# A change to a kernel

A Trainium2 kernel in raw Bass. Each change is traced through the code before it is run; then its result is given, and at the end why.

## The inputs

From the reference program:

~~~python
kernel_name = 'mk_pixart_seq_d4_seqx_r8_5ee1e1'
~~~

The reference program's inputs, by name, type and shape:

~~~text
x: float32 [16, 128, 128]
cond_1024: float32 [16, 128]
ctx_1024: float32 [16, 77, 128]
mask_BxS2_bf1: bool [16, 77]
mask_SxS_bk0: bool [128, 128]
L0_xcond_W_mod: float32 [128, 768]
L0_xcond_b_mod: float32 [768]
L0_xcond_W_qkv: float32 [128, 384]
L0_xcond_b_qkv: float32 [384]
L0_xcond_W_proj: float32 [128, 128]
L0_xcond_b_proj: float32 [128]
L0_xcond_W_qc: float32 [128, 128]
L0_xcond_b_qc: float32 [128]
L0_xcond_W_kvc: float32 [128, 256]
L0_xcond_b_kvc: float32 [256]
L0_xcond_W_cproj: float32 [128, 128]
L0_xcond_b_cproj: float32 [128]
L0_xcond_W_mlp1: float32 [128, 512]
L0_xcond_b_mlp1: float32 [512]
L0_xcond_W_mlp2: float32 [512, 128]
L0_xcond_b_mlp2: float32 [128]
L1_xcond_adaln_w: float32 [128, 768]
L1_xcond_adaln_b: float32 [768]
L1_xcond_qkv_w: float32 [128, 384]
L1_xcond_qkv_b: float32 [384]
L1_xcond_sa_proj_w: float32 [128, 128]
L1_xcond_sa_proj_b: float32 [128]
L1_xcond_q_w: float32 [128, 128]
L1_xcond_q_b: float32 [128]
L1_xcond_kv_w: float32 [128, 256]
L1_xcond_kv_b: float32 [256]
L1_xcond_ca_proj_w: float32 [128, 128]
L1_xcond_ca_proj_b: float32 [128]
L1_xcond_fc1_w: float32 [128, 512]
L1_xcond_fc1_b: float32 [512]
L1_xcond_fc2_w: float32 [512, 128]
L1_xcond_fc2_b: float32 [128]
L2_xcond_ln1_w: float32 [256, 128]
L2_xcond_ln1_b: float32 [256]
L2_xcond_ln2_w: float32 [256, 128]
L2_xcond_ln2_b: float32 [256]
L2_xcond_ln3_w: float32 [256, 128]
L2_xcond_ln3_b: float32 [256]
L2_xcond_qkv_w: float32 [384, 128]
L2_xcond_sa_out_w: float32 [128, 128]
L2_xcond_q_w: float32 [128, 128]
L2_xcond_k_w: float32 [128, 128]
L2_xcond_v_w: float32 [128, 128]
L2_xcond_ca_out_w: float32 [128, 128]
L2_xcond_ffn_w1: float32 [512, 128]
L2_xcond_ffn_b1: float32 [512]
L2_xcond_ffn_w2: float32 [128, 512]
L2_xcond_ffn_b2: float32 [128]
L3_xcond_adaLN_W: float32 [128, 1152]
L3_xcond_adaLN_b: float32 [1152]
L3_xcond_norm1_w: float32 [128]
L3_xcond_qkv_W: float32 [128, 384]
L3_xcond_attn_out_W: float32 [128, 128]
L3_xcond_normc_w: float32 [128]
L3_xcond_cq_W: float32 [128, 128]
L3_xcond_ck_W: float32 [128, 128]
L3_xcond_cv_W: float32 [128, 128]
L3_xcond_co_W: float32 [128, 128]
L3_xcond_norm2_w: float32 [128]
L3_xcond_mlp_W1: float32 [128, 512]
L3_xcond_mlp_b1: float32 [512]
L3_xcond_mlp_W2: float32 [512, 128]
L3_xcond_mlp_b2: float32 [128]
~~~

## The kernel

This version passes the check below. Parts that the changes do not touch are left out, as marked.

~~~python
from contextlib import ExitStack
import numpy as np
import concourse.bass as bass
from concourse import mybir
ALU = mybir.AluOpType
ACT = mybir.ActivationFunctionType
AX = mybir.AxisListType
F32 = mybir.dt.float32
BF16 = mybir.dt.bfloat16
U8 = mybir.dt.uint8
B, N, D = 16, 128, 128
H, HD = 16, 8
C = 77
FF = 512
NC = FF // D
GB = 2
GROUPS = B // GB
TOK = GB * N
HG = 4
NHG = H // HG
PARTS = 3
STACK = (3, 2, 1)
LOADS = 32 * len(STACK)
VT, VW = 6, 32
# ... lines 25 to 29 left out
SELF, CROSS, MLP = range(3)
# ... lines 31 to 35 left out
PHASES = [
    phase(SELF, 0, mod=0, gate=0, bias=0, qk=0),
    phase(CROSS, 0, bias=1, qk=2),
    phase(MLP, 0, mod=1, gate=1, bias=2, gelu="tanh"),
    phase(SELF, 1, mod=2, gate=2, bias=3, qk=4),
    phase(CROSS, 1, bias=4, qk=6),
    phase(MLP, 1, mod=3, gate=3, bias=5, gelu="tanh"),
    phase(SELF, 2, mod=4, rope=0, eps=1),
    phase(CROSS, 2, mod=5, rope=1, eps=1),
    phase(MLP, 2, mod=6, bias=6, eps=1, gelu="erf"),
    phase(SELF, 3, mod=7, gate=4, rope=2, mask=True, eps=1),
    phase(CROSS, 3, mod=8, gate=5, mask=True, eps=1),
    phase(MLP, 3, mod=9, gate=6, bias=7, eps=1, gelu="tanh"),
]
NMOD, NGATE, NBIAS, NLAYER, NROPE = 10, 7, 8, 4, 3
# ... lines 51 to 59 left out
class Unit:
    def __init__(self, p, i, parity):
        self.p, self.i, self.par = p, i, parity
        self.kind, self.layer = p["kind"], p["layer"]
        self.T = N if self.kind == SELF else C
        self.attends = self.kind != MLP
    def n(self, sort="unit"):
        return self.p[sort + "0"] + self.i
    def seq(self, b=0):
        return GB * self.i + b
def static(n):
# ... lines 71 to 89 stand in the diff
          smask, cmask, cmask_t, ident, identb, jmask4, sel, ropec, ropes, out):
    with ExitStack() as ctx:
        def sb(name, shape, dt=F32):
            return ctx.enter_context(nc.sbuf_tensor(name, shape, dt))
        X = sb("X", [N, B, D])
        W = sb("W", [D, NLAYER, WEND])
        WR = sb("WR", [D, NROPE, 2, D])
        SCL = sb("SCL", [D, NMOD, B])
        SHF = sb("SHF", [D, NMOD, B])
        CTXT = sb("CTXT", [D, B * C])
        CTXN = sb("CTXN", [D, B * C])
        COLB = sb("COLB", [D, 8])
        ROWB = sb("ROWB", [N, NBIAS, D])
        ROWV = sb("ROWV", [N, 8, VC])
        MLPB = sb("MLPB", [D, NLAYER, NC])
        ID = sb("ID", [N, N])
        IDB = sb("IDB", [N, N], BF16)
        J4 = sb("J4", [N, HG])
        SEL = sb("SEL", [N, GB * NHG, N], BF16)
        RC = sb("RC", [D, NROPE, 2 * TOK])
        RS = sb("RS", [D, NROPE, 2 * TOK])
        SM = sb("SM", [N, N], BF16)
        CM = sb("CM", [N, B, C], BF16)
# ... lines 113 to 119 stand in the diff
        HELD = sb("HELD", [N, 1])
        MV = sb("MV", [N, GB, 2])
        VE = sb("VE", [N, GB])
        RSTD = sb("RSTD", [N, GB])
        XNT = sb("XNT", [D, 2, TOK])
        GATE = sb("GATE", [N, 2, GB, D])
        CG = sb("CG", [D, 2, GB * C])
        CMG = sb("CMG", [N, 2, GB, C], BF16)
        CMTG = sb("CMTG", [C, 2, GB])
        WORK = sb("WORK", [D, 4, 2 * TOK])
        QKT, T1, T2, R1 = [WORK[:, k, :] for k in range(4)]
        PT = sb("PT", [D, PARTS, 2 * TOK], BF16)
        QH = sb("QH", [N, 2, H, TOK], BF16)
        KH = sb("KH", [N, 2, H * TOK], BF16)
        VX = sb("VX", [N, 2, GB, VC])
        VXC = sb("VXC", [N, 2, GB, VC])
        MX = sb("MX", [N, GB * H])
        MHL = sb("MHL", [N, 2, N // 2], BF16)
        MBD = sb("MBD", [N, 2, HG, N], BF16)
# ... lines 139 to 141 left out
        OSB = sb("OSB", [N // 2, GB, 2 * N])
        RDEN = sb("RDEN", [N, H])
        OQ = sb("OQ", [N, GB, D])
        OT = sb("OT", [D, GB, N])
        YT = sb("YT", [N, 2, GB, D])
        CRAW = PR[:, 0, :].rearrange("p (b d) -> p b d", b=B)
        MODW = PR[:, 1, :]
        GATEW = HT[:, :, :, :].rearrange("p u c t -> p (u c t)")[:, 0:NGATE * D]
        G = WORK[0:B, :, :].rearrange("p a t -> p (a t)")[:, 0:2 * NGATE * D].rearrange("p (a c) -> p a c", a=2)
        CS = sb("CS", [D, 2, B])
# ... lines 152 to 160 left out
        SC = ctx.enter_context(nc.psum_tensor("SC", [N, 4, 512], F32))
        POA = ctx.enter_context(nc.psum_tensor("POA", [N, 512], F32))
        POB = ctx.enter_context(nc.psum_tensor("POB", [N, 512], F32))
        TP = ctx.enter_context(nc.psum_tensor("TP", [N, 2, 512], F32))
        TR, PY = TP[:, 0, :], TP[:, 1, :]
        PYOT = PY[:, 2 * D:3 * D]
        PYM = PY[:, 3 * D:3 * D + N // 2].bitcast(BF16)
        flat = TP[:, :, :].rearrange("p a c -> p (a c)")
        own_a = flat[:, 0:3 * (N + HD)].rearrange("p (i s) -> p i s", s=N + HD)[:, :, 0:N]\
            .rearrange("p i (t c) -> p i t c", c=VW)[:, :, :, 0:HD]
        own_b = flat[:, 3 * N:3 * N + 2 * (N // 2 + HD)].rearrange("p (i s) -> p i s", s=N // 2 + HD)[:, :, 0:N // 2]\
# ... lines 172 to 178 stand in the diff
                 "s_psum mx_ready neg_hi neg_ready m_psum mbd_ready st_psum p_ready o_psum oa_ready ob_ready "
                 "tr_psum rden_ready oq_ready ot_psum ot_ready y_psum yt_ready gated x_ready h_psum h_ready").split()
        S = {k: ctx.enter_context(nc.semaphore("s_" + k)) for k in names}
        x_in = [ctx.enter_context(nc.semaphore(f"s_x_in{i}")) for i in range(4)]
        w_in = [ctx.enter_context(nc.semaphore(f"s_w_in{i}")) for i in range(NLAYER)]
        block = ctx.enter_context(nc.Block())
        NCONST, NSMALL = 6, 9
        def wait(eng, name, value):
            if not isinstance(value, int) or value > 0:
                eng.wait_ge(S[name], value)
        def wl(layer, at, width=D):
# ... lines 190 to 192 left out
        def width(u):
            return TOK + GB * u.T
# ... lines 195 to 197 left out
        def _(sp):
# ... lines 199 to 209 left out
            def ahead(*values):
                return [v if isinstance(v, int) else sp.to_reg(v) for v in values]
            def stack(u):
                a = u.n("att")
                loaded, split, left, used = ahead(LOADS * a, a + 1, 32 * (a + 1), 4 * (a - 1))
                wait(sp, "qk_in", loaded)
                wait(sp, "part3", split)
                wait(sp, "st_psum", used)
                sp.dma_start(q_dram[u.par].rearrange("x r t -> r x t"), PT[:, :, 0:TOK]).then_inc(S["parts_out"], 16)
                sp.dma_start(k_dram(u)[u.par].rearrange("x r t -> r x t"), PT[:, :, TOK:width(u)])\
                  .then_inc(S["parts_out"], 16)
                wait(sp, "parts_out", left)
                row = 0
                for part, n in enumerate(STACK):
                    sp.dma_start(QH[row:row + HD * n, u.par, :, :].rearrange("r h t -> r (h t)"),
                                 q_dram[u.par, 0:n].rearrange("x (d h) t -> (x d) (h t)", d=HD)).then_inc(S["qk_in"], 16)
                    sp.dma_start(KH[row:row + HD * n, u.par, 0:H * GB * u.T],
                                 k_dram(u)[u.par, part].rearrange("(d h) t -> d (h t)", d=HD)
                                 .unsqueeze(0).to_broadcast([n, HD, H * GB * u.T])).then_inc(S["qk_in"], 16)
# ... lines 229 to 250 stand in the diff
            sp.dma_start(WR[:, :, :, :], wrot).then_inc(S["wrot_in"], 16)
            sp.dma_start(CTXT[:, :], ctx_t).then_inc(S["ctxt_in"], 16)
            alone(unit, -1)
            run(sp, unit)
            sp.wait_ge(S["out_done"], 16 * GROUPS)
        @block.scalar
        def _(act):
            for dst, src in ((ID[:, :], ident), (IDB[:, :], identb), (J4[:, :], jmask4),
                             (SEL[:, :, :], sel), (RC[:, :, :], ropec), (RS[:, :, :], ropes)):
                act.dma_start(dst, src).then_inc(S["const_in"], 16)
# ... lines 261 to 267 left out
            act.dma_start(MU8[0:C, N:N + B], cmask_t).then_inc(S["small_in"], 16)
            act.dma_start(CM8[:, :], cmask).then_inc(S["small_in"], 16)
            act.dma_start(GATEW, gatew).then_inc(S["gatew_in"], 16)
            act.dma_start(G[:, 0, :], gateb.partition_broadcast(B)).then_inc(S["gatew_in"], 16)
            act.wait_ge(S["cond_in"], 16)
            act.activation(CT[:, 0, :], CS[:, 1, :], ACT.Exp, scale=-1.0).then_inc(S["silu_exp"], 1)
            for part in range(2):
                if part:
                    act.wait_ge(S["mod_psum"], 1)
                act.dma_start(MODW[:, 0:NMOD * D], modw[:, part * NMOD * D:(part + 1) * NMOD * D])\
                   .then_inc(S["mods_in"], 16)
            act.wait_ge(S["ct_psum"], 1)
            with act.Fori(0, GROUPS) as i:
# ... lines 281 to 296 stand in the diff
                if u.p["rope"] is not None:
                    wait(act, "rotated", u.n("rope") + 1)
                    act.activation(PT[:, 0, 0:end], QKT[:, 0:end], ACT.Copy).then_inc(S["part1"], 1)
                    return
                wait(act, "qk_psum", a + 1)
                if u.p["qk"] is None:
                    act.activation(PT[:, 0, 0:end], POB[:, 0:end], ACT.Copy).then_inc(S["part1"], 1)
                    return
                for k, (lo, hi) in enumerate(((0, TOK), (TOK, end))):
                    c = u.p["qk"] + k
                    last = act.activation(PT[:, 0, lo:hi], POB[:, lo:hi], ACT.Identity, bias=COLB[:, c:c + 1])
                last.then_inc(S["part1"], 1)
            def second_part(u):
                a, end = u.n("att"), width(u)
                wait(act, "rest1", a + 1)
                act.activation(PT[:, 1, 0:end], R1[:, 0:end], ACT.Copy).then_inc(S["part2"], 1)
            def transposed(u, b):
                wait(act, "ot_psum", 2 * u.n("att") + b + 1)
                act.activation(OT[:, b, :], PYOT, ACT.Copy).then_inc(S["ot_ready"], 1)
            def probabilities(u, k):
                b, pr = divmod(k, 2)
                more = {}
                if u.p["mask"] and u.kind == CROSS:
                    more = dict(bias=CMTG[:, u.par, b:b + 1])
                wait(act, "st_psum", 4 * u.n("att") + k + 1)
                act.activation(PR[0:u.T, b, pr * 1024:pr * 1024 + 1024], SC[0:u.T, 2:4, :],
                               ACT.Exp, **more).then_inc(S["p_ready"], 1)
            def outputs(u, b):
                wait(act, "o_psum", 2 * u.n("att") + b + 1)
                act.activation(OSA[:, b, :], POA[:, 0:3 * N], ACT.Copy).then_inc(S["oa_ready"], 1)
            def hidden(u):
                f = ACT.Gelu if u.p["gelu"] == "erf" else ACT.Gelu_apprx_tanh
                for c in range(NC):
# ... lines 330 to 336 stand in the diff
                if now:
# ... lines 338 to 381 stand in the diff
            pool.memset(QH[:, :, :, :], 0.0).then_inc(S["const_set"], 1)
            pool.memset(KH[:, :, :], 0.0).then_inc(S["const_set"], 1)
            pool.memset(VXC[:, :, :, :], 0.0).then_inc(S["const_set"], 1)
# ... lines 385 to 404 stand in the diff
                pool.tensor_tensor(PT[:, 2, 0:end], R1[:, 0:end], PT[:, 1, 0:end], ALU.subtract)\
                    .then_inc(S["part3"], 1)
            def masks(u):
                wait(pool, "p_ready", 4 * (u.n("att") - 1))
                hold()
                pool.tensor_copy(CMG[:, u.par, :, :], CM[:, bass.ds(u.seq(), GB), :]).then_inc(S["cm_ready"], 1)
                pool.tensor_copy(CMTG[:, u.par, :], CMT[:, bass.ds(u.seq(), GB)]).then_inc(S["cm_ready"], 1)
            def add(u):
                mine = bass.ds(u.seq(), GB)
                wait(pool, "yt_ready", u.n() + 1)
                if u.p["gate"] is not None:
                    wait(pool, "gate_in", 16 * (u.n("gated") + 1))
                    pool.tensor_tensor(YT[:, u.par, :, :], YT[:, u.par, :, :], GATE[:, u.par, :, :], ALU.mult)\
# ... lines 418 to 432 stand in the diff
                pool.wait_ge(w_in[layer], 16)
                for at in (WQ, CQ):
                    pool.tensor_scalar(wl(layer, at), wl(layer, at), SCALE, None, ALU.mult)\
                        .then_inc(S["wq_scaled"], 1)
            pool.wait_ge(S["wrot_in"], 16)
            for k in range(NROPE):
                pool.tensor_scalar(WR[:, k, 0, :], WR[:, k, 0, :], SCALE, None, ALU.mult)\
                    .then_inc(S["wq_scaled"], 1)
            pool.wait_ge(S["ct_ready"], GROUPS)
            pool.wait_ge(S["ctxt_in"], 16)
            pool.wait_ge(S["mask_ready"], 3)
            run(pool, unit)
        @block.vector
        def _(dve):
            dve.wait_ge(S["silu_exp"], 1)
            dve.tensor_scalar(CT[:, 1, :], CT[:, 0, :], 1.0, None, ALU.add).then_inc(S["silu_step"], 1)
            dve.wait_ge(S["silu_step"], 1)
            dve.reciprocal(CT[:, 2, :], CT[:, 1, :]).then_inc(S["silu_step"], 1)
            dve.wait_ge(S["silu_step"], 2)
            dve.tensor_tensor(CS[:, 0, :], CS[:, 1, :], CT[:, 2, :], ALU.mult).then_inc(S["cond_ready"], 1)
            dve.wait_ge(S["small_in"], 16 * NSMALL)
            dve.wait_ge(S["const_set"], 5)
            for dst, src in ((SM[:, :], MU8[:, 0:N]), (CMT[:, :], MU8[0:C, N:N + B]),
                             (CM[0:1, :, :], CM8[:, :].rearrange("p (b c) -> p b c", b=B))):
                dve.tensor_scalar(dst, src, -1.0, BIG, ALU.add, ALU.mult).then_inc(S["mask_ready"], 1)
            for part, dst in ((0, SCL), (1, SHF)):
                dve.wait_ge(S["mod_psum"], part + 1)
                dve.tensor_tensor(dst[:, :, :],
                                  PY[:, part * 256:part * 256 + NMOD * B].rearrange("p (s b) -> p s b", b=B),
                                  MODB[:, part * NMOD:(part + 1) * NMOD].unsqueeze(2).to_broadcast([D, NMOD, B]),
                                  ALU.add).then_inc(S["mod_step"], 1)
            dve.wait_ge(S["mod_step"], 1)
            dve.tensor_scalar(SCL[:, :, :], SCL[:, :, :], 1.0, None, ALU.add).then_inc(S["mod_step"], 1)
# ... lines 466 to 471 stand in the diff
                dve.tensor_tensor(G[:, 1, lo:hi], SC[0:B, k, 0:hi - lo], G[:, 0, lo:hi], ALU.add)\
                   .then_inc(S["g_ready"], 1)
            for k in (0, 2, 4, 6):
                dve.tensor_scalar(COLB[:, k:k + 1], COLB[:, k:k + 1], SCALE, None, ALU.mult).then_inc(S["mask_ready"], 1)
            dve.wait_ge(S["ctx_in"], 16)
            with dve.Fori(0, GROUPS) as i:
                for b in range(GB):
                    stats = dve.bn_stats(ST[0:C, b, :], CRAW[0:C, bass.ds(GB * i + b, 1), :])
                stats.then_inc(S["cstats"], 1)
                dve.wait_ge(S["cstats"], i + 1)
                dve.tensor_copy(HOLD[0:C, :], ST[0:C, 0, 0:1])
                for b in range(GB):
                    moments = dve.bn_aggr(MV[0:C, b, :], ST[0:C, b, :])
                moments.then_inc(S["cmoments"], 1)
                dve.wait_ge(S["crstd"], i + 1)
                dve.wait_ge(S["ct_psum"], i)
                for b in range(GB):
                    norm = dve.tensor_scalar(XN[0:C, b, :], CRAW[0:C, bass.ds(GB * i + b, 1), :], MV[0:C, b, 0:1],
                                             RSTD[0:C, b:b + 1], ALU.subtract, ALU.mult)
                norm.then_inc(S["cn_ready"], 1)
# ... lines 492 to 499 stand in the diff
                wait(dve, "ln_stats", n + 1)
                dve.tensor_copy(HOLD[:, :], ST[:, 0, 0:1])
                for b in range(GB):
                    ins = dve.bn_aggr(MV[:, b, :], ST[:, b, :])
                ins.then_inc(S["ln_moments"], 1)
            def normalise(u):
                n = u.n()
                wait(dve, "rstd_ready", n + 1)
                wait(dve, "xnt_psum", n)
                for b in range(GB):
                    ins = dve.tensor_scalar(XN[:, b, :], X[:, bass.ds(u.seq(b), 1), :], MV[:, b, 0:1],
                                            RSTD[:, b:b + 1], ALU.subtract, ALU.mult)
                ins.then_inc(S["xn_ready"], 1)
# ... lines 513 to 519 stand in the diff
                else:
                    row = ROWB[:, u.p["bias"]:u.p["bias"] + 1, :].to_broadcast([N, GB, D])
                    dve.tensor_tensor(YT[:, u.par, :, :], y, row, ALU.add).then_inc(S["yt_ready"], 1)
            def v_tiles(u):
                a = u.n("att")
                wait(dve, "v_psum", a + 1)
                dst = VX if u.kind == SELF else VXC
                k = u.p["att0"] // GROUPS
                dve.tensor_tensor(dst[0:u.T, u.par, :, :], POA[0:u.T, 0:GB * VC].rearrange("p (b c) -> p b c", b=GB),
                                  ROWV[0:u.T, k:k + 1, :].to_broadcast([u.T, GB, VC]), ALU.add)\
                   .then_inc(S["v_ready"], 1)
            def rotated(u):
                a, end = u.n("att"), width(u)
# ... lines 533 to 544 left out
                if u.p["qk"] is None:
                    src = POB if u.p["rope"] is None else QKT
# ... lines 547 to 549 left out
                for k, (lo, hi) in enumerate(((0, TOK), (TOK, end))):
                    c = u.p["qk"] + k
                    last = dve.scalar_tensor_tensor(out=R1[:, lo:hi], in0=POB[:, lo:hi], scalar=COLB[:, c:c + 1],
                                                    in1=PT[:, 0, lo:hi], op0=ALU.add, op1=ALU.subtract)
                last.then_inc(S["rest1"], 1)
            def maxima(u, k):
                wait(dve, "s_psum", 4 * u.n("att") + k + 1)
                bank = SC[:, 0:2, 0:HG * u.T].rearrange("p g (h k) -> p g h k", h=HG)
                dve.tensor_reduce(MX[:, 8 * k:8 * k + 8].rearrange("p (g h) -> p g h", g=2), bank, AX.X, ALU.max)\
                   .then_inc(S["mx_ready"], 1)
            def divide(u, b):
# ... lines 561 to 567 left out
                dve.tensor_tensor(OQ[:, b, 96:128].rearrange("p (i t d) -> p i t d", i=2, t=2), own_b,
                                  RDEN[:, 12:16].rearrange("p (i t) -> p i t", i=2).unsqueeze(3)
                                  .to_broadcast([N, 2, 2, HD]), ALU.mult).then_inc(S["oq_ready"], 1)
            def outputs(u, b):
                wait(dve, "o_psum", 2 * u.n("att") + b + 1)
                dve.tensor_copy(OSB[:, b, :], POB[0:N // 2, 0:2 * N]).then_inc(S["ob_ready"], 1)
            def negated(u):
                a = u.n("att")
                wait(dve, "mx_ready", 4 * (a + 1))
                dve.tensor_scalar(MHL[:, 0, 0:GB * H], MX[:, :], -1.0, None, ALU.mult).then_inc(S["neg_hi"], 1)
                wait(dve, "neg_hi", a + 1)
                dve.scalar_tensor_tensor(out=MHL[:, 1, 0:GB * H], in0=MX[:, :], scalar=-1.0, in1=MHL[:, 0, 0:GB * H],
                                         op0=ALU.mult, op1=ALU.subtract).then_inc(S["neg_ready"], 1)
            def spread(u):
                a = u.n("att")
# ... lines 583 to 615 stand in the diff
                if now:
                    outputs(u, 1)
                if soon:
                    spread(nxt)
            dve.wait_ge(S["const_in"], 16 * NCONST)
            dve.wait_ge(S["const_set"], 10)
# ... lines 622 to 627 stand in the diff
        @block.tensor
        def _(pe):
            def mm(o, l, r, start=True, stop=True, **more):
                return pe.matmul(o, l, r, start=start, stop=stop, **more)
            pe.wait_ge(S["cond_ready"], 1)
            for part in range(2):
                pe.wait_ge(S["mods_in"], 16 * (part + 1))
                for k in range(NMOD):
                    at = part * 256 + k * B
                    last = mm(PY[:, at:at + B], MODW[:, k * D:k * D + D], CS[:, 0 if k < 4 else 1, :])
                last.then_inc(S["mod_psum"], 1)
                pe.wait_ge(S["mod_step"], part + 1)
            pe.wait_ge(S["gatew_in"], 32)
            mm(SC[0:B, 0, 0:4 * D], CS[:, 0, :], GATEW[:, 0:4 * D]).then_inc(S["g_psum"], 1)
            mm(SC[0:B, 1, 0:3 * D], CS[:, 1, :], GATEW[:, 4 * D:7 * D]).then_inc(S["g_psum"], 1)
            pe.wait_ge(S["const_in"], 16 * NCONST)
            with pe.Fori(0, GROUPS) as i:
                pe.wait_ge(S["cn_ready"], i + 1)
                pe.wait_ge(S["ct_ready"], i)
                for b in range(GB):
                    last = pe.transpose(TR[:, b * C:b * C + C], XN[0:C, b, :], ID[0:C, 0:C])
                last.then_inc(S["ct_psum"], 1)
            pe.wait_ge(S["ct_ready"], GROUPS)
            pe.wait_ge(S["g_ready"], 2)
            pe.wait_ge(S["const_set"], 10)
            def normed(u):
                wait(pe, "xnt_ready", GB * u.n())
                wait(pe, "xn_ready", u.n() + 1)
                for b in range(GB):
                    last = pe.transpose(TR[:, b * N:b * N + N], XN[:, b, :], ID[:, :])
                last.then_inc(S["xnt_psum"], 1)
            def source(u):
# ... lines 660 to 680 stand in the diff
                    mm(TR[:, 0:TOK], WR[:, u.p["rope"], 0, :], x)
                    last = mm(TR[:, TOK:end], WR[:, u.p["rope"], 1, :], src)
                last.then_inc(S["qk_psum"], 1)
            def keys(u, h, b):
                k = KH[:, u.par, 0:H * GB * u.T].rearrange("p (h t) -> p h t", h=H)
                return k[:, h, b * u.T:b * u.T + u.T]
            def scores(u, k):
                b, a = k // 2, u.n("att")
# ... lines 689 to 694 left out
                for bank in range(2):
# ... lines 696 to 703 left out
                    for j in range(HG):
                        last = mm(whole[:, j, :], QH[:, u.par, HG * g + j, b * N:b * N + N], keys(u, HG * g + j, b),
                                  start=not masked, skip_group_check=masked)
                last.then_inc(S["s_psum"], 1)
            def shifted(u, k):
                b, pr = divmod(k, 2)
                a = u.n("att")
                wait(pe, "p_ready", 4 * a + k)
                masked = u.p["mask"] and u.kind == SELF
                for bank in range(2):
                    g = 2 * pr + bank
                    dst = SC[0:u.T, 2 + bank, :].rearrange("p (h q) -> p h q", h=HG)
                    if masked:
                        mm(dst, SM[:, :], IDB[:, :].unsqueeze(1).to_broadcast([N, HG, N]), stop=False,
                           skip_group_check=True)
                    else:
                        mm(dst, SEL[:, NHG * b + g, 0:u.T], MBD[:, u.par, :, :], stop=False, skip_group_check=True)
                    for j in range(HG):
                        last = mm(dst[:, j, :], keys(u, HG * g + j, b), QH[:, u.par, HG * g + j, b * N:b * N + N],
                                  start=False, stop=not masked, skip_group_check=True)
                    if masked:
                        last = mm(dst, SEL[:, NHG * b + g, 0:u.T], MBD[:, u.par, :, :], start=False, skip_group_check=True)
                last.then_inc(S["st_psum"], 1)
            def values(u, b):
                wait(pe, "p_ready", 4 * u.n("att") + 2 * b + 2)
                v = (VX if u.kind == SELF else VXC)[:, u.par, b, :]
                for t, heads in enumerate(TILE_HEADS):
                    bank, row = (POA, t) if t < 4 else (POB, t - 4)
                    n = len(heads) * N
                    last = mm(bank[VW * row:VW * row + VW, 0:n], v[:, VW * t:VW * t + VW],
                              PR[:, b, heads[0] * N:heads[0] * N + n])
                last.then_inc(S["o_psum"], 1)
            def to_rows(u, b):
                k = 2 * u.n("att") + b
                wait(pe, "oa_ready", k + 1)
                wait(pe, "ob_ready", k + 1)
                for i in range(3):
                    pe.transpose(TR[:, i * N:i * N + N], OSA[:, b, i * N:i * N + N], ID[:, :])
                for i in range(2):
                    at = 3 * N + i * N // 2
                    last = pe.transpose(TR[:, at:at + N // 2], OSB[:, b, i * N:i * N + N], ID[0:N // 2, 0:N // 2])
                last.then_inc(S["tr_psum"], 1)
# ... lines 746 to 748 left out
            def project_out(u, b):
                wait(pe, "ot_ready", 2 * u.n("att") + b + 1)
                last = mm(PY[:, b * D:b * D + D], OT[:, b, :], wl(u.layer, weights(u)[3]))
                if b == GB - 1:
                    last.then_inc(S["y_psum"], 1)
            def hidden(u, chunks):
                for c in chunks:
                    wait(pe, "h_ready", NC * (u.n("mlp") - 1) + c + 1)
                    mm(SC[:, c, 0:TOK], wl(u.layer, W1 + c * D), XNT[:, u.par, :]).then_inc(S["h_psum"], 1)
            def mlp_out(u):
                wait(pe, "h_ready", NC * (u.n("mlp") + 1))
                wait(pe, "yt_ready", u.n())
                for b in range(GB):
                    for c in range(NC):
# ... lines 763 to 822 stand in the diff
                    wait(pe, "oa_ready", 2 * u.n("att") + 1)
                    wait(pe, "ob_ready", 2 * u.n("att") + 1)
                    values(u, 1)
                if soon:
                    wait(pe, "neg_ready", nxt.n("att") + 1)
# ... lines 828 to 835 stand in the diff
def kernel(**inputs):
    import ml_dtypes
    import concourse.bacc as bacc
    from concourse.bass_utils import run_bass_kernel_spmd
    t = {k: np.asarray(v) for k, v in inputs.items()}
# ... lines 841 to 855 left out
    def layer(q, k, v, o, cq, ck, cv, co, w1, w2):
# ... lines 857 to 872 left out
    scale = [(a["W_mod"], a["b_mod"], 1), (a["W_mod"], a["b_mod"], 4), (b["adaln_w"], b["adaln_b"], 1),
# ... lines 874 to 892 left out
    row = np.arange(N)
# ... lines 894 to 897 left out
    width = row // H
# ... lines 899 to 902 left out
    pos[1, :TOK] = np.tile(tok, GB)
    pos[1, TOK:TOK + GB * C] = np.tile(np.arange(C), GB)
# ... lines 905 to 924 left out
~~~

## The check

Each version is built for the chip and then run in the instruction-level simulator with its race detector on. The run must end, and the outputs must be finite and agree with the reference within bounds. A version can fail by a data race, a semaphore race, a deadlock, NaN or inf, wrong values, a read of memory that it has not written, or a refusal by the build. The simulator fills memory that was never written with NaN and refuses most reads of bytes that still belong to an earlier tile. The race detector takes semaphore waits and drains, with what follows from them, as order. Queue order serves between TensorE's matmuls and transposes, except in the row-tile case below; on another engine it does not order a compute instruction's write after an earlier compute instruction's read, whatever the distance. It also counts as data races, when nothing orders them, two engines on one PSUM bank and 32-partition quadrant, reads included; two matmuls from different row tiles of one tiling mode into one bank and quadrant; and two Pool instructions in which different Q7 cores both read or both write the same 16 partitions, the cores being counted from each operand's start partition. A wait on an engine's compute instruction covers its earlier compute instructions. Most reads of SBUF or PSUM bytes last written under another tensor's name are refused, padding included.

## Change 1, to the kernel above

~~~diff
--- before.py
+++ after.py
@@ -71,19 +71,32 @@
     if 0 <= n < GROUPS * len(PHASES):
         return Unit(PHASES[n // GROUPS], n % GROUPS, n % 2)
     return None
+class Rows:
+    def __init__(self, n, i, parity):
+        self.number, self.i, self.par = n, i, parity
+    def n(self):
+        return self.number
+    def seq(self, b=0):
+        return GB * self.i + b
 def alone(unit, n):
-    unit(*[static(m) for m in (n - 1, n, n + 1, n + 2)])
+    last = n + 3 < GROUPS * len(PHASES)
+    unit(*[static(m) for m in (n - 1, n, n + 1, n + 2)], Rows(n + 3, (n + 3) % GROUPS, (n + 3) % 2) if last else None)
 def run(eng, unit):
     for k, p in enumerate(PHASES):
         first = GROUPS * k
+        if p is PHASES[-1]:
+            for n in range(first, first + GROUPS + 1):
+                alone(unit, n)
+            return
         alone(unit, first)
         alone(unit, first + 1)
         with eng.Fori(1, GROUPS // 2 - 1) as pair:
             for odd in range(2):
-                unit(*[Unit(p, pair * 2 + (odd + m), (odd + m) % 2) for m in (-1, 0, 1, 2)])
+                third = pair * 2 + (odd + 3)
+                unit(*[Unit(p, pair * 2 + (odd + m), (odd + m) % 2) for m in (-1, 0, 1, 2)],
+                     Rows(third + first, third % GROUPS if odd else third, (odd + 3) % 2))
         alone(unit, first + GROUPS - 2)
         alone(unit, first + GROUPS - 1)
-    alone(unit, GROUPS * len(PHASES))
 VC = VT * VW
 WQ, WK, WV, WO, CQ, CK, CV, CO, W1, W2, WEND = np.cumsum([0, D, D, VC, D, D, D, VC, D, FF, FF]).tolist()
 def build(nc, x, cond_t, ctx_tok, ctx_t, w, wrot, modw, modb, gatew, gateb, normw, colb, rowb, rowv, mlpb,
@@ -113,7 +126,9 @@
         CMT = sb("CMT", [C, B])
         ONE = sb("ONE", [N, N], BF16)
         NHALF = sb("NHALF", [N, GB])
-        EPS = sb("EPS", [N, 2, GB])
+        EPS = sb("EPS", [N, len(PHASES) * GROUPS * GB])
+        LSC = sb("LSC", [D, len(PHASES), B])
+        LSH = sb("LSH", [D, len(PHASES), B])
         XN = sb("XN", [N, GB, D])
         ST = sb("STAT", [N, GB, 6])
         HOLD = sb("HOLD", [N, 1])
@@ -172,7 +187,7 @@
             .rearrange("p i (t c) -> p i t c", c=VW)[:, :, :, 0:HD]
         sums = TR.rearrange("p (n c) -> p n c", c=VW)[:, :, ONE_AT]
         names = ("cond_in mods_in gatew_in small_in ctx_in ctxt_in const_in wrot_in gate_out gate_in out_done "
-                 "silu_exp silu_step cond_ready mod_psum mod_step mods_ready g_psum g_ready mask_ready const_set "
+                 "silu_exp silu_step cond_ready mod_psum mod_step mods_ready lset ls_ready g_psum g_ready mask_ready const_set "
                  "wq_scaled cstats cmoments cvar crstd cn_ready ct_psum ct_ready "
                  "ln_stats ln_moments var_eps rstd_ready xn_ready xnt_psum xnt_ready cg_ready cm_ready "
                  "qk_psum v_psum rope_parts rotated part1 rest1 part2 part3 parts_out qk_in v_ready "
@@ -229,22 +244,23 @@
                     row += HD * n
             def gates(u):
                 if u.p["gate"] is not None:
-                    used, last = ahead(u.n() - 1, 16 * u.n("gated"))
+                    used, last = ahead(u.n() - 1 + GROUPS, 16 * u.n("gated"))
                     wait(sp, "x_ready", used)
                     wait(sp, "gate_in", last)
                     at = u.p["gate"] * D
                     sp.dma_start(GATE[:, u.par, :, :],
                                  gate_dram[bass.ds(u.seq(), GB), at:at + D].partition_broadcast(N))\
                       .then_inc(S["gate_in"], 16)
-            def unit(prev, u, nxt, nxt2):
+            def unit(prev, u, nxt, nxt2, rows):
                 if nxt2 and nxt2.attends:
                     stack(nxt2)
                 if nxt:
                     gates(nxt)
                 if prev and prev.p is PHASES[-1]:
-                    wait(sp, "x_ready", *ahead(prev.n() + 1))
+                    wait(sp, "x_ready", *ahead(prev.n() + 1 + GROUPS))
                     sp.dma_start(out[bass.ds(prev.seq(), GB)].rearrange("b t d -> t b d"),
                                  X[:, bass.ds(prev.seq(), GB), :]).then_inc(S["out_done"], 16)
+            alone(unit, -3)
             alone(unit, -2)
             for layer in range(1, NLAYER):
                 sp.dma_start(W[:, layer, :], w[layer]).then_inc(w_in[layer], 16)
@@ -281,16 +297,13 @@
                 act.wait_ge(S["ct_psum"], i + 1)
                 act.activation(CTXN[:, bass.ds(GB * C * i, GB * C)], TR[:, 0:GB * C], ACT.Copy)\
                    .then_inc(S["ct_ready"], 1)
+            scales, shifts = [t[:, :, :].rearrange("p k b -> p (k b)") for t in (LSC, LSH)]
             def normed(u):
                 wait(act, "xnt_psum", u.n() + 1)
-                m = u.p["mod"]
-                if m is None:
-                    act.activation(XNT[:, u.par, :], TR[:, 0:TOK], ACT.Copy).then_inc(S["xnt_ready"], GB)
-                    return
-                for b in range(GB):
-                    s = bass.ds(u.seq(b), 1)
+                for b in range(GB):
+                    row = bass.ds(GB * u.n() + b, 1)
                     act.activation(XNT[:, u.par, b * N:b * N + N], TR[:, b * N:b * N + N], ACT.Identity,
-                                   bias=SHF[:, m, s], scale=SCL[:, m, s]).then_inc(S["xnt_ready"], 1)
+                                   bias=shifts[:, row], scale=scales[:, row]).then_inc(S["xnt_ready"], 1)
             def first_part(u):
                 a, end = u.n("att"), width(u)
                 wait(act, "parts_out", 32 * a)
@@ -330,7 +343,7 @@
                     wait(act, "h_psum", NC * u.n("mlp") + c + 1)
                     act.activation(HT[:, u.par, c, :], SC[:, c, 0:TOK], f,
                                    bias=MLPB[:, u.layer, c:c + 1]).then_inc(S["h_ready"], 1)
-            def unit(prev, u, nxt, nxt2):
+            def unit(prev, u, nxt, nxt2, rows):
                 late = prev and prev.attends
                 now = u and u.attends
                 ahead = nxt2 and nxt2.attends
@@ -338,44 +351,53 @@
                     if u.p["mask"] and u.kind == CROSS:
                         wait(act, "cm_ready", 2 * (u.i + 1))
                     probabilities(u, 0)
+                if ahead:
+                    first_part(nxt2)
                 if late:
                     transposed(prev, 0)
-                if nxt2:
-                    normed(nxt2)
                 if now:
                     probabilities(u, 1)
                 if ahead:
-                    first_part(nxt2)
                     second_part(nxt2)
                 if now:
                     probabilities(u, 2)
                 if late:
                     transposed(prev, 1)
                 if now:
+                    outputs(u, 0)
                     probabilities(u, 3)
-                if now:
-                    outputs(u, 0)
+                if rows:
+                    normed(rows)
+                if now:
                     outputs(u, 1)
                 if nxt and not nxt.attends:
                     hidden(nxt)
-            act.wait_ge(S["mods_ready"], 1)
+            act.wait_ge(S["ls_ready"], 6)
             act.wait_ge(S["const_in"], 16 * NCONST)
             act.wait_ge(S["mask_ready"], 7)
             act.wait_ge(S["gate_out"], 16)
+            alone(unit, -3)
             alone(unit, -2)
             alone(unit, -1)
             run(act, unit)
         @block.gpsimd
         def _(pool):
             def hold():
-                pool.tensor_tensor(HELD[:, :], NHALF[:, 0:1], NHALF[:, 0:1], ALU.mult)
+                return pool.tensor_tensor(HELD[:, :], NHALF[:, 0:1], NHALF[:, 0:1], ALU.mult)
             pool.memset(NHALF[:, :], -0.5).then_inc(S["const_set"], 1)
-            pool.memset(EPS[:, 0, :], 1e-6).then_inc(S["const_set"], 1)
-            pool.memset(EPS[:, 1, :], 1e-5).then_inc(S["const_set"], 1)
+            per = GROUPS * GB
+            fine = [p["eps"] for p in PHASES].index(1) * per
+            pool.memset(EPS[:, 0:fine], 1e-6).then_inc(S["const_set"], 1)
+            pool.memset(EPS[:, fine:], 1e-5).then_inc(S["const_set"], 1)
+            pool.memset(LSC[:, :, :], 1.0).then_inc(S["lset"], 1)
+            pool.memset(LSH[:, :, :], 0.0).then_inc(S["lset"], 1)
             pool.memset(ONE[:, :], 0.0).then_inc(S["const_set"], 1)
             pool.memset(CM[:, :, :], 0.0).then_inc(S["const_set"], 1)
             pool.wait_ge(S["const_set"], 5)
             pool.memset(ONE[0:1, :], 1.0).then_inc(S["const_set"], 1)
+            for k in range(4):
+                pool.wait_ge(x_in[k], 16)
+            hold().then_inc(S["x_ready"], GROUPS)
             pool.wait_ge(w_in[0], 16)
             for at in (WQ, CQ):
                 pool.tensor_scalar(wl(0, at), wl(0, at), SCALE, None, ALU.mult).then_inc(S["wq_scaled"], 1)
@@ -385,20 +407,20 @@
             pool.memset(MHL[:, :, :], 0.0).then_inc(S["const_set"], 1)
             with pool.Fori(0, GROUPS) as i:
                 pool.wait_ge(S["cmoments"], i + 1)
-                pool.tensor_tensor(VE[0:C, :], MV[0:C, :, 1], EPS[0:C, 0, :], ALU.add).then_inc(S["cvar"], 1)
+                pool.tensor_tensor(VE[0:C, :], MV[0:C, :, 1], EPS[0:C, 0:GB], ALU.add).then_inc(S["cvar"], 1)
                 pool.wait_ge(S["cvar"], i + 1)
                 pool.tensor_tensor(RSTD[0:C, :], VE[0:C, :], NHALF[0:C, :], ALU.pow).then_inc(S["crstd"], 1)
             def moments(u):
                 n = u.n()
                 wait(pool, "ln_moments", n + 1)
-                pool.tensor_tensor(VE[:, :], MV[:, :, 1], EPS[:, u.p["eps"], :], ALU.add).then_inc(S["var_eps"], 1)
+                pool.tensor_tensor(VE[:, :], MV[:, :, 1], EPS[:, bass.ds(n * GB, GB)], ALU.add).then_inc(S["var_eps"], 1)
                 wait(pool, "var_eps", n + 1)
                 pool.tensor_tensor(RSTD[:, :], VE[:, :], NHALF[:, :], ALU.pow).then_inc(S["rstd_ready"], 1)
-                if u.kind == CROSS:
-                    wait(pool, "v_psum", u.n("att"))
-                    hold()
-                    src = CTXN if u.layer == 0 else CTXT
-                    pool.tensor_copy(CG[:, u.par, :], src[:, bass.ds(C * u.seq(), GB * C)]).then_inc(S["cg_ready"], 1)
+            def context(u):
+                wait(pool, "v_psum", u.n("att"))
+                hold()
+                src = CTXN if u.layer == 0 else CTXT
+                pool.tensor_copy(CG[:, u.par, :], src[:, bass.ds(C * u.seq(), GB * C)]).then_inc(S["cg_ready"], 1)
             def third_part(u):
                 a, end = u.n("att"), width(u)
                 wait(pool, "part2", a + 1)
@@ -418,15 +440,18 @@
                         .then_inc(S["gated"], 1)
                     wait(pool, "gated", u.n("gated") + 1)
                 pool.tensor_tensor(X[:, mine, :], X[:, mine, :], YT[:, u.par, :, :], ALU.add).then_inc(S["x_ready"], 1)
-            def unit(prev, u, nxt, nxt2):
+            def unit(prev, u, nxt, nxt2, rows):
                 if nxt and nxt.kind == CROSS and nxt.p["mask"]:
                     masks(nxt)
-                if nxt2:
-                    moments(nxt2)
+                if rows:
+                    moments(rows)
                 if nxt2 and nxt2.attends:
                     third_part(nxt2)
+                if nxt2 and nxt2.kind == CROSS:
+                    context(nxt2)
                 if prev:
                     add(prev)
+            alone(unit, -3)
             alone(unit, -2)
             alone(unit, -1)
             for layer in range(1, NLAYER):
@@ -466,6 +491,18 @@
             dve.wait_ge(S["mod_step"], 3)
             dve.tensor_tensor(SCL[:, NMOD - 3:NMOD, :], SCL[:, NMOD - 3:NMOD, :],
                               NORMW[:, :].unsqueeze(2).to_broadcast([D, 3, B]), ALU.mult).then_inc(S["mods_ready"], 1)
+            dve.wait_ge(S["mods_ready"], 1)
+            dve.wait_ge(S["lset"], 2)
+            runs = []
+            for n, p in enumerate(PHASES):
+                if p["mod"] is not None:
+                    if n and PHASES[n - 1]["mod"] is not None:
+                        runs[-1][2] += 1
+                    else:
+                        runs.append([n, p["mod"], 1])
+            for dst, src in ((LSC, SCL), (LSH, SHF)):
+                for to, at, many in runs:
+                    dve.tensor_copy(dst[:, to:to + many, :], src[:, at:at + many, :]).then_inc(S["ls_ready"], 1)
             dve.wait_ge(S["gatew_in"], 32)
             for k, (lo, hi) in enumerate(((0, 4 * D), (4 * D, NGATE * D))):
                 dve.wait_ge(S["g_psum"], k + 1)
@@ -492,8 +529,7 @@
             dve.wait_ge(S["ct_psum"], GROUPS)
             def stats(u):
                 n = u.n()
-                if u.p is not PHASES[0]:
-                    dve.wait_ge(S["x_ready"], n - GROUPS + 1)
+                wait(dve, "x_ready", n + 1)
                 for b in range(GB):
                     ins = dve.bn_stats(ST[:, b, :], X[:, bass.ds(u.seq(b), 1), :])
                 ins.then_inc(S["ln_stats"], 1)
@@ -513,7 +549,7 @@
             def residual(u):
                 n = u.n()
                 wait(dve, "y_psum", n + 1)
-                wait(dve, "x_ready", n - 1)
+                wait(dve, "x_ready", n - 1 + GROUPS)
                 y = PY[:, 0:GB * D].rearrange("p (b d) -> p b d", b=GB)
                 if u.p["bias"] is None:
                     dve.tensor_copy(YT[:, u.par, :, :], y).then_inc(S["yt_ready"], 1)
@@ -583,33 +619,33 @@
                 wait(dve, "m_psum", a + 1)
                 dve.tensor_tensor(MBD[:, u.par, :, :], PYM.unsqueeze(1).to_broadcast([N, HG, N]),
                                   J4[:, :].unsqueeze(2).to_broadcast([N, HG, N]), ALU.mult).then_inc(S["mbd_ready"], 1)
-            def unit(prev, u, nxt, nxt2):
+            def unit(prev, u, nxt, nxt2, rows):
                 late = prev and prev.attends
                 now = u and u.attends
                 soon = nxt and nxt.attends
                 ahead = nxt2 and nxt2.attends
-                if nxt2:
-                    stats(nxt2)
+                if rows:
+                    stats(rows)
                 if soon:
                     v_tiles(nxt)
                 if late:
                     divide(prev, 0)
-                if nxt2:
-                    normalise(nxt2)
-                if soon:
-                    maxima(nxt, 0)
                 if ahead:
                     rotated(nxt2)
+                if soon:
+                    maxima(nxt, 0)
                 if late:
                     divide(prev, 1)
+                if rows:
+                    normalise(rows)
                 if soon:
                     maxima(nxt, 1)
+                if now:
+                    outputs(u, 0)
+                if soon:
+                    maxima(nxt, 2)
                 if prev:
                     residual(prev)
-                if soon:
-                    maxima(nxt, 2)
-                if now:
-                    outputs(u, 0)
                 if soon:
                     maxima(nxt, 3)
                     negated(nxt)
@@ -622,6 +658,7 @@
             for k in range(4):
                 dve.wait_ge(x_in[k], 16)
             dve.wait_ge(S["gate_out"], 16)
+            alone(unit, -3)
             alone(unit, -2)
             alone(unit, -1)
             run(dve, unit)
@@ -660,21 +697,26 @@
                 return XNT[:, u.par, :] if u.kind == SELF else CG[:, u.par, :]
             def project_v(u):
                 wait(pe, "oa_ready", 2 * (u.n("att") - 1))
+                if u.kind == CROSS:
+                    wait(pe, "cg_ready", u.n("cross") + 1)
                 for b in range(GB):
                     last = mm(POA[0:u.T, b * VC:b * VC + VC], source(u)[:, b * u.T:b * u.T + u.T],
                               wl(u.layer, weights(u)[2], VC))
                 last.then_inc(S["v_psum"], 1)
             def project_qk(u):
                 wq, wk = [wl(u.layer, k) for k in weights(u)[:2]]
-                x, src, end = XNT[:, u.par, :], source(u)[:, 0:GB * u.T], width(u)
+                x, end = XNT[:, u.par, :], width(u)
+                src = x
+                if u.kind == CROSS:
+                    src = (CTXN if u.layer == 0 else CTXT)[:, bass.ds(C * u.seq(), GB * C)]
                 wait(pe, "xnt_ready", GB * (u.n() + 1))
-                if u.kind == CROSS:
-                    wait(pe, "cg_ready", u.n("cross") + 1)
                 wait(pe, "ob_ready", 2 * (u.n("att") - 2))
                 if isinstance(u.i, int) and u.i == 0:
                     layer = u.layer
                     pe.wait_ge(w_in[layer], 16)
                     pe.wait_ge(S["wq_scaled"], 2 * layer + 2 if layer < 2 else 2 * NLAYER + NROPE)
+                    if u.kind == CROSS:
+                        pe.wait_ge(S["ctxt_in"], 16)
                 last = mm(POB[:, 0:TOK], wq, x)
                 last = mm(POB[:, TOK:end], wk, src)
                 if u.p["rope"] is not None:
@@ -763,60 +805,64 @@
                         last = mm(PY[:, b * D:b * D + D], HT[:, u.par, c, b * N:b * N + N], wl(u.layer, W2 + c * D),
                                   start=c == 0, stop=c == NC - 1)
                 last.then_inc(S["y_psum"], 1)
-            def unit(prev, u, nxt, nxt2):
+            def unit(prev, u, nxt, nxt2, rows):
                 late = prev and prev.attends
                 now = u and u.attends
                 soon = nxt and nxt.attends
                 ahead = nxt2 and nxt2.attends
-                if late:
-                    to_rows(prev, 0)
                 if now:
                     wait(pe, "mbd_ready", u.n("att") + 1)
                     shifted(u, 0)
+                if nxt and not soon and not now:
+                    wait(pe, "xnt_ready", GB * (nxt.n() + 1))
+                    hidden(nxt, range(NC))
+                if late:
+                    if nxt2:
+                        wait(pe, "xnt_ready", GB * (nxt2.n() + 1))
+                    to_rows(prev, 0)
+                if ahead:
+                    if late:
+                        wait(pe, "oq_ready", 2 * prev.n("att") + 1)
+                    project_qk(nxt2)
                 if late:
                     wait(pe, "yt_ready", prev.n())
                     to_features(prev, 0)
-                if nxt and not soon and not now:
-                    wait(pe, "xnt_ready", GB * (nxt.n() + 1))
-                    hidden(nxt, range(NC))
-                if nxt2:
-                    normed(nxt2)
                 if now:
                     shifted(u, 1)
-                if late:
-                    project_out(prev, 0)
-                if ahead:
-                    project_qk(nxt2)
                 if soon:
                     if u and not now:
                         wait(pe, "h_ready", NC * (u.n("mlp") + 1))
                     scores(nxt, 0)
-                if now:
-                    shifted(u, 2)
                 if late:
-                    if nxt2:
-                        wait(pe, "xnt_ready", GB * (nxt2.n() + 1))
+                    project_out(prev, 0)
                     if ahead:
                         wait(pe, "rest1", nxt2.n("att") + 1)
                     to_rows(prev, 1)
+                if now:
+                    shifted(u, 2)
                 if soon:
                     scores(nxt, 1)
                 if now:
-                    shifted(u, 3)
+                    if soon:
+                        wait(pe, "v_ready", nxt.n("att") + 1)
+                    if ahead:
+                        wait(pe, "rest1", nxt2.n("att") + 1)
+                    values(u, 0)
                 if late:
                     to_features(prev, 1)
+                if now:
+                    shifted(u, 3)
                 if soon:
                     scores(nxt, 2)
                 if late:
                     project_out(prev, 1)
                 if u and not now:
                     mlp_out(u)
-                if now:
-                    if soon:
-                        wait(pe, "v_ready", nxt.n("att") + 1)
-                    if ahead:
+                lone = nxt and not soon and now
+                if rows and not lone:
+                    if ahead and not late:
                         wait(pe, "rest1", nxt2.n("att") + 1)
-                    values(u, 0)
+                    normed(rows)
                 if soon:
                     scores(nxt, 3)
                 if now:
@@ -828,8 +874,12 @@
                     pe.transpose(PYM, MHL[:, :, :].rearrange("p a c -> p (a c)"), IDB[:, :]).then_inc(S["m_psum"], 1)
                 if ahead:
                     project_v(nxt2)
-                if nxt and not soon and now:
+                if lone:
+                    wait(pe, "xnt_ready", GB * (nxt.n() + 1))
                     hidden(nxt, range(NC))
+                    if rows:
+                        normed(rows)
+            alone(unit, -3)
             alone(unit, -2)
             alone(unit, -1)
             run(pe, unit)
~~~

### Trace

1. The diff, in order.
 - `Rows`, `alone`, `run`: a fifth argument for unit n+3; the last phase is unrolled statically.
 - `EPS` becomes [N, 192]; `LSC` and `LSH` [D, 12, 16] are added.
 - Semaphores `lset` and `ls_ready` are added; `x_ready` is offset by GROUPS.
 - SP: waits in `gates` and the output store.
 - ACT: `normed` reads `LSC`/`LSH`; `first_part`, `outputs(u, 0)` and `normed` move.
 - Pool: two memsets, a counted `hold`, `moments(rows)`, and a separate `context` that fills CG.
 - DVE: six copies into `LSC`/`LSH`; `stats`, `normalise`, `rotated` and `residual` move.
 - PE: `project_qk` reads CTXN/CTXT directly. The unit order changes over TR, PY, POA, POB and SC.

2. Indices. In the Fori, `pair` is 1, 2. With pair=1, odd=0, `third`=5, and with odd=1 it is 6. With pair=2 it is 7, then 8; `third % GROUPS` gives 0 and the number is first+8, the next phase's unit 0. Parity `(odd + 3) % 2` is 1, 0, 1, 0, matching 5, 6, 7, 8. The static calls cover n = first, first+1, first+6 and first+7. The last phase runs 88 to 96; rows is None from n=93, and n=96 retains the add of unit 95. `alone(unit, -3)` gives rows 0 with all four units None, on all five engines. The `%` on a register expression is a builder matter no printed line settles; it remains a risk.

3. Tables. `eps` first becomes 1 at phase 6, so `fine`=96. Unit 48 reads columns 96:98, the first 1e-5 pair. The context loop uses `EPS[0:C, 0:GB]`, 1e-6. The `runs` list is [0,0,1], [2,1,2], [5,3,7]: phases 2,3 take mods 1,2, and phases 5 to 11 take mods 3 to 9. Three runs by two tables meet `wait_ge(S["ls_ready"], 6)`. Phases 1 and 4 keep scale 1 and shift 0. Column `GB * u.n() + b` is 16·phase + 2·i + b, the right sequence.

 Who writes first? Pool memsets, then DVE waits `lset` 2 before the copies, and `mod_step` 3 and `mods_ready` 1 order SCL and SHF. `const_set` still reaches 5 before the ONE row and 10 in total. Growth is about 2.3 KiB; the unseen allocations prevent a full total, and the visible ones are far below the usable size.

4. `x_ready`. Pool waits all four `x_in` and then `hold().then_inc(S["x_ready"], GROUPS)`. `stats(rows)` at unit n needs n+4; after add(n-5) the count is 8+(n-5)+1 = n+4. At unit n, adds through n-2 precede, so no cycle exists. Residual n needs n+7, the add of n-2, protecting YT's parity. The output store needs n+9, add n. Only Pool increments it, so no other increment can meet a wait.

5. LN buffers one unit earlier. Does bn_aggr overwrite MV while the earlier `normalise` reads it? On DVE, `wait(dve, "ln_stats", n + 1)` follows bn_stats issued after that normalise, so it covers it. ST is protected because normalise waits `rstd_ready`, which follows `ln_moments`. RSTD is written after Pool waits the newer `ln_moments`, covering the earlier normalise. XN waits `xnt_psum` n.

 X: rows is sequence group (n+3)%8 while add(prev) writes (n-1)%8; they are four apart.

6. XNT has two halves, and unit n+3 overwrites n+1. Readers of n+1 are `project_qk` and `project_v` in unit n-1, or `hidden(nxt)` in unit n. PE issues hidden early when u does not attend; when `lone`, it issues hidden before `normed(rows)`. ACT waits the later `xnt_psum`, which covers them. This closes.

7. TR, the shared bank. Start with a fully attending middle unit.
 - `to_rows(prev, 0)` waits `xnt_ready` for nxt2, so ACT has left TR.
 - Rope matmuls in `project_qk` wait `oq_ready` 2·att+1, so divide(prev,0) has finished.
 - `to_rows(prev, 1)` waits `rest1`, which follows rotated's reads.
 - `normed(rows)` waits `xn_ready`; DVE issued divide(prev,1) before normalise, so that is covered.
 Where prev is an MLP, `ahead and not late` waits `rest1` before normed. Without ahead, the divide remains covered by `xn_ready`.

8. POB and POA. `project_qk` for attention a waits `ob_ready` 2(a-2), both outputs of prev. `values(u, 0)` waits nxt's `v_ready` and nxt2's `rest1`, so ACT and DVE have left both banks. `values(u, 1)` waits the first outputs. `project_v` waits `oa_ready` 2(a-1), u's two outputs.

 PY: does PYM collide with the moved residual? `negated` comes after residual on DVE, and PE waits `neg_ready` before PYM. In the next unit, `mbd_ready` precedes `to_features`. `mlp_out(u)` waits `yt_ready` u.n(), residual(prev).

9. Deadlock in a middle unit. PE runs shifted 0, to_rows 0, project_qk, to_features 0, shifted 1, scores 0. DVE supplies divide 0, rotated, maxima 0; ACT supplies first_part before transposed 0. PE then needs rest1, available without later PE work. scores 1 needs maxima 0. values 0 needs probabilities 1. DVE then does normalise, maxima 1, outputs 0, maxima 2 and residual, whose `y_psum` comes from project_out 1, before PE's normed. ACT issues transposed 1, outputs 0 and probabilities 3 before waiting for normed. scores 3 follows.

 In a `lone` unit ACT waits for normed before outputs(u,1). PE's values(u,1) needs the first outputs and probabilities 3, which ACT issues before that wait, and hidden needs older `h_ready` and nxt's `xnt_ready`; normed is therefore reached. For MLP u with SELF nxt, mlp_out waits residual(prev), whose preceding maxima 2 comes from scores 2, already issued. No cycle appears.

10. Direct context reads. CTXN is complete at PE's earlier `ct_ready` GROUPS wait; CTXT is covered by `ctxt_in` at i == 0. Both are SBUF fp32 moving operands, 154 columns, and the output stays within one bank as the Trainium skill's PSUM page requires. CG is now read only by project_v, after `cg_ready`; `context` waits the preceding attention's `v_psum`, which covers the older parity.

11. R1: rotated no longer follows a normalise. Its printed R1 write reads PT part 0 from ACT, and first_part waits `parts_out` 32·a; SP's DMA waited `part3`, so earlier Pool reads of R1 are ordered. The rope lines 533 to 544 are left out, so their own waits cannot be checked.

12. Weighed: no fault is found. The riskiest new access is normed(rows) overwriting TR and XNT; `xn_ready`, `rest1` and the hidden-before-normed order close it. Residual risk is the register modulo and the omitted rope waits. The forecast is a pass.

Verdict before the run: it passes the check (chance of passing: 77 in 100).

### Result

The version passed the check.

## Why change 1 passed

A near version failed with a data race:

~~~text
PsumBankConflict: PSUM bank conflict (core 0): PE WRITE(TP) and the earlier Activation READ(TP) both use PSUM bank 6, partitions 0-31, and nothing orders them: the earlier instruction is Activation instruction #229 and engine PE is only synchronized with Activation instructions through #227.
Prior Instruction I-1742 : ACT Activation out=[dt.float32@XNT_set+384:[[512, 128], [1, 128]]] in=[dt.float32@TP_set+128:[[1024, 128], [1, 128]], dt.float32@LSH_set+35:[[192, 128], [1, 1]], dt.float32@LSC_set+35:[[192, 128], [1, 1]], 0] func=ActivationFunctionType.Identity  update:S[s_xnt_ready]++1
[cut]
~~~

From that version to this one:

~~~diff
--- before.py
+++ after.py
@@ -818,4 +818,6 @@
                     hidden(nxt, range(NC))
                 if late:
+                    if nxt2:
+                        wait(pe, "xnt_ready", GB * (nxt2.n() + 1))
                     to_rows(prev, 0)
                 if ahead:
~~~

The riskiest place is TR, which is `TP[:, 0, :]`. ACT's `normed(rows)` reads it, and in the next unit PE overwrites it in `to_rows(prev, 0)`. The line that keeps this right is `wait(pe, "xnt_ready", GB * (nxt2.n() + 1))`, the one the near version lacks.

ACT issues `outputs(u, 0)`, `probabilities(u, 3)`, `normed(rows)`, `outputs(u, 1)`. `to_rows(prev, 0)` waits only for the first outputs, so `oa_ready` does not cover `normed`. Where the previous unit ran `project_v(nxt2)`, its wait on `oa_ready` for both outputs already covered it. Where nxt2 was an MLP, `if ahead:` skipped that.

The message fits. `LSH_set+35` is 2·17 + 1, so the read is unit 17, b=1, and XNT offset 384 is parity 1. PE next writes TR with prev 14, u 15, nxt2 17. At u 14, nxt2 was 16, an MLP. PE was ordered through #227, likely `probabilities(u, 3)`, and #229 is the second `normed` read. The message does not print the PE instruction; `to_rows(prev, 0)` is likely.

The rule comes from the message and the Trainium skill's PSUM page: two engines on one bank and quadrant need order, reads included.

On a chip. No chip run of this version is shown, and a pass in the simulator leaves that open.

The trace in hindsight. The forecast was right. Step 7 decided it: "`to_rows(prev, 0)` waits `xnt_ready` for nxt2, so ACT has left TR" names the line whose absence failed the near version. It did not work out why other waits cover some units and not u 15, whose previous unit had an MLP as nxt2.

One figure in step 3 is loose: "about 2.3 KiB" is 768 + 768 + 768 − 16 = 2,288 bytes, or 2.23 KiB. The other counts hold on recount.

Step 2's doubt about `%` on a register expression is settled by the build. Step 11 rested on left-out lines 533 to 544, and step 3's space remark on unseen allocations; the pass settles both for this check.

To carry over. When an engine's read of a PSUM bank is moved between two of its counted instructions, check whether the next writer's wait counts the read itself or a compute instruction after it. Check it also in units where an optional call such as `project_v` is skipped.
